# A change to a kernel

A Trainium2 kernel in Tile. Each change is traced through the code before it is run; then its result is given, and at the end why.

## The inputs

From the reference program:

~~~python
kernel_name = 'mk_xattn_seq_d2_seqx_r4_f62b4f'
~~~

The reference program's inputs, by name, type and shape:

~~~text
x: float32 [8, 256, 512]
ctx_2048: float32 [8, 256, 512]
mask_1x1xSxS2_fc1: float32 [1, 1, 256, 256]
mask_Bx1xSxS2_ff1: float32 [8, 1, 256, 256]
L0_xattn_ln1_s: float32 [512]
L0_xattn_ln1_b: float32 [512]
L0_xattn_w_qkv: float32 [512, 1536]
L0_xattn_b_qkv: float32 [1536]
L0_xattn_w_ao: float32 [512, 512]
L0_xattn_b_ao: float32 [512]
L0_xattn_ln2_s: float32 [512]
L0_xattn_ln2_b: float32 [512]
L0_xattn_w_q: float32 [512, 512]
L0_xattn_b_q: float32 [512]
L0_xattn_w_kv: float32 [512, 1024]
L0_xattn_b_kv: float32 [1024]
L0_xattn_w_co: float32 [512, 512]
L0_xattn_b_co: float32 [512]
L0_xattn_ln3_s: float32 [512]
L0_xattn_ln3_b: float32 [512]
L0_xattn_w1: float32 [512, 2048]
L0_xattn_b1: float32 [2048]
L0_xattn_w2: float32 [2048, 512]
L0_xattn_b2: float32 [512]
L1_xattn_ln1_w: float32 [512]
L1_xattn_ln1_b: float32 [512]
L1_xattn_ln2_w: float32 [512]
L1_xattn_ln2_b: float32 [512]
L1_xattn_maa_x: float32 [512]
L1_xattn_maa_w1: float32 [512, 160]
L1_xattn_maa_w2: float32 [5, 32, 512]
L1_xattn_maa_stack: float32 [1, 5, 512]
L1_xattn_time_decay: float32 [512]
L1_xattn_td_w1: float32 [512, 64]
L1_xattn_td_w2: float32 [64, 512]
L1_xattn_u: float32 [32, 16, 1]
L1_xattn_Wr: float32 [512, 512]
L1_xattn_Wk: float32 [512, 512]
L1_xattn_Wv: float32 [512, 512]
L1_xattn_Wg: float32 [512, 512]
L1_xattn_Wo: float32 [512, 512]
L1_xattn_gn_w: float32 [512]
L1_xattn_gn_b: float32 [512]
L1_xattn_ffn_maa_k: float32 [512]
L1_xattn_ffn_maa_r: float32 [512]
L1_xattn_Wfk: float32 [512, 512]
L1_xattn_Wfr: float32 [512, 512]
L1_xattn_Wfv: float32 [512, 512]
~~~

## The kernel

This version passes the check below. Parts that the changes do not touch are left out, as marked.

~~~python
from contextlib import ExitStack, nullcontext
import concourse.bass as bass
import concourse.tile as tile
from concourse import mybir
from concourse._compat import with_exitstack
F32 = mybir.dt.float32
F32R = mybir.dt.float32r
AF = mybir.ActivationFunctionType
ALU = mybir.AluOpType
AX = mybir.AxisListType
PSUM = bass.MemoryType.PSUM
DRAM = bass.MemoryType.DRAM
I32 = mybir.dt.int32
P = 128
D = 512
KC = 4
T = 256
EPS = 1e-5
CV = {}
_at = 0
for _n, _w in (
    ("ln1s", 4), ("ln1b", 4), ("bqkv", 12), ("ln2s", 4), ("ln2b", 4), ("bq", 4), ("bkv", 8),
    ("ln3s", 4), ("ln3b", 4), ("b1", 16), ("n1w", 4), ("n1b", 4), ("n2w", 4), ("n2b", 4),
    ("maax", 4), ("stack", 20), ("fmk", 4), ("fmr", 4), ("gnw", 4), ("gnb", 4),
):
    CV[_n] = (_at, _w)
    _at += _w
NCV = _at
RV = {n: i for i, n in enumerate(("bao", "bco", "b2", "td"))}
def slots(text):
    r = {}
    for item in text.split():
        name, at = item.split(":")
        r[name] = []
        for part in at.split(","):
            lo, _, hi = part.partition("-")
            r[name] += [f"{lo[0]}{i}" for i in range(int(lo[1:]), int((hi or lo)[1:]) + 1)]
    return r
SLOTS = {
    "attn": slots(
        "x:a0,a1 xr:a2 y:a3 u:a4-a7 s:a8-a11 v:a12,a13 ch:a14 cl:a15 stk:a16-a21 "
        "w:a16-a23 w1:d1,d3 e:b0-b3 pt:a22-a25 rb:b9 mc:d0,d1 mn:d2,d3 row:b8 sums:c0 mx:c1 rs_:c2 rsp:c3 cp:c4,c6"
    ),
    "mlp": slots("w:a8-a11 x:a0,a1 xr:a2 y:a3 u:a4-a7 hf:a12,a13 hid:a16-a23 row:b8"),
    "time": slots(
        "w:a24,a25 x:a0 xs:a4-a7 y:a3 s:a8-a11 m2h:d0 m2g:a14,a15 n:b0,b1 d2:b9 m1:d1 xn:d2 xa:d3,a13 xb:d5 "
        "in:a16-a19 ob:a12 vm:a20,a21 r0t:a22 sts:a23 on_:a2 "
        "ks:b2,b3 X:a24,a25 A:a1 sq:b8 cm:c2 gr:c3 dts:c6 s0t:c7"
    ),
    "chan": slots(
        "w:a6,a7 yn:a0,d1 g:d3 x4:a14 x5:a15 s:a8-a11,a3,a13 xs:a4,a5 kk:a6,a7 rr:b0,b1 kf:d0,d2"
    ),
}
SEQ = (
    "a0 b0 a1 e0 c0 b1 a2 e1 c1 d0 b2 a3 e2 c2 d1 b3 a4 e3 c3 d2 b4 a5 e4 c4 d3 b5 a6 e5 c5 d4 b6 a7 e6 c6 b7 "
    "e7 p0 o0 p1 t0 o1 d5 c7 p2 k0 r0 t1 v0 o2 p3 k1 r1 d6 t2 v1 o3 p4 k2 r2 t3 v2 o4 p5 k3 r3 d7 "
    "t4 v3 o5 p6 k4 r4 t5 v4 o6 p7 k5 r5 t6 v5 o7 k6 r6 t7 v6 k7 r7 v7"
)
BANKS = {
    "attn": slots("mm:k0,k1 sc:k2,k3 tr:k4,k5 cx:k6,k7"),
    "mlp": slots("tp:k4,k5 o:k0-k3 out:k6,k7"),
    "time": slots("tp:k2,k3 o:k0,k1 lo:k4 wtp:k5 up:k6,k7"),
    "chan": slots("tp:k2,k4 o:k5 o2:k1,k3,k0"),
}
AT = {
    "a": -0.5, "b": -8.75, "e": 1.8, "c": -9.5, "d": -9.3,
    "t": 6.5, "v": 7.65, "o": 5.8, "p": 4.9, "k": 7.05, "r": 7.2,
}
PACE = 1000
def r32(ap):
    return ap.bitcast(F32)
@with_exitstack
def block_kernel(ctx: ExitStack, tc: tile.TileContext, a: dict, out: bass.AP):
    nc = tc.nc
    NB = out.shape[0]
    V, S, G, TE = nc.vector, nc.scalar, nc.gpsimd, nc.tensor
    const = ctx.enter_context(tc.tile_pool(name="const", bufs=1))
    dram = ctx.enter_context(tc.tile_pool(name="dram", bufs=1, space=DRAM))
    wpool = ctx.enter_context(tc.tile_pool(name="w", bufs=4))
    wst = ctx.enter_context(tc.tile_pool(name="wst", bufs=2))
    wk = ctx.enter_context(tc.tile_pool(name="wk", bufs=1))
    psp = ctx.enter_context(tc.tile_pool(name="ps", bufs=1, space=PSUM))
    w = wst.tile([P, D], F32, name="w")
    nc.sync.dma_start(out=w[:, 0:P], in_=a["ident"])
    identr = const.tile([P, P], F32R, name="ident")
    V.tensor_copy(identr, w[:, 0:P])
    ident = r32(identr)
    cv = const.tile([P, NCV], F32, name="cv")
    nc.sync.dma_start(out=cv, in_=a["cvec"])
    pm = const.tile([P, 4], F32, name="pm")
    nc.sync.dma_start(out=pm, in_=a["pmask"])
    hl = const.tile([P, 2], F32, name="hl")
    nc.sync.dma_start(out=hl, in_=a["hilo"])
    pick = const.tile([8, P], F32R, name="pick")
    w = wst.tile([P, D], F32, name="w")
    nc.sync.dma_start(out=w[0:8, 0:P], in_=a["pick"])
    V.tensor_copy(pick, w[0:8, 0:P])
    nhalf = const.tile([P, 2], F32, name="nhalf")
    G.memset(nhalf, -0.5)
    def c(name, i):
        at, _ = CV[name]
        return cv[:, at + i : at + i + 1]
    phase, turn = [""], {}
    def wt(name, shape, dt=F32):
        tag = name
        if name in SLOTS[phase[0]]:
            tags = SLOTS[phase[0]][name]
            i = turn.get((phase[0], name), 0)
            turn[phase[0], name] = i + 1
            tag = tags[i % len(tags)]
        return wk.tile(shape, dt, name=name, tag=tag)
    def bank(kind, shape):
        kind = {"attn": {"tp": "mm", "o": "mm", "out": "mm"}, "time": {"mp": "tp"}}.get(phase[0], {}).get(kind, kind)
        tags = BANKS[phase[0]][kind]
        i = turn.get((phase[0], kind, "bank"), 0)
        turn[phase[0], kind, "bank"] = i + 1
        return psp.tile(shape, F32, name=kind, tag=tags[i % len(tags)])
    def load_row(name, tag="row"):
        t = wt(tag, [P, D])
        nc.sync.dma_start(out=t, in_=a["rvec"][RV[name] : RV[name] + 1, :].broadcast_to([P, D]))
        return t
    def centred(w, n, m=None):
        m = wt("cm", [P, n]) if m is None else m
        w3 = w.rearrange("p (h j) -> p h j", j=16)
        V.tensor_reduce(m, w3, AX.X, ALU.add)
        V.scalar_tensor_tensor(w3, m.unsqueeze(2).broadcast_to([P, n, 16]), -1.0 / 16.0, w3, ALU.mult, ALU.add)
    def load_unit(src, tag="w", centre=False, heads=False):
        hi, lo = wpool.tile([P, KC, D], F32R, name="whi"), wpool.tile([P, KC, D], F32R, name="wlo")
        n = 2 if SLOTS[phase[0]][tag][0][0] == "a" else 1
        for k in range(0, KC, n):
            w = wt(tag, [P, n, D])
            if heads:
                for i in range(4):
                    nc.sync.dma_start(out=w[32 * i : 32 * i + 32, 0, :], in_=src[P * i + 32 * k : P * i + 32 * k + 32, :])
            else:
                nc.sync.dma_start(out=w, in_=src[k * P : (k + n) * P, :].rearrange("(k p) d -> p k d", p=P))
            if centre:
                centred(w.rearrange("p k d -> p (k d)"), n * 32)
            S.copy(hi[:, k : k + n, :], w)
            V.tensor_tensor(lo[:, k : k + n, :], w, r32(hi[:, k : k + n, :]), ALU.subtract)
        return hi, lo
    def by_heads(name, i):
        t = wt("cp", [P, KC])
        for hm in range(4):
            for hc in range(4):
                nc.sync.dma_start(out=t[32 * hc : 32 * hc + 32, hm : hm + 1], in_=c(name, i + hc)[32 * hm : 32 * hm + 32, :])
        return t
    latest = [None]
    def mm3(o, ah, al, bh, bl, first, last):
        TE.matmul(o, ah, bh, start=first, stop=False)
        TE.matmul(o, ah, bl, start=False, stop=False)
        latest[0] = TE.matmul(o, al, bh, start=False, stop=last)
    def layernorm(x, xn=None, act=False):
        st = wt("st", [P, 2, 6])
        mv = wt("mv", [P, 2, 2])
        for t in range(2):
            V.bn_stats(st[:, t, :], x[:, t, :])
            V.bn_aggr(mv[:, t, :], st[:, t, :])
        rstd = wt("rstd", [P, 2])
        G.tensor_scalar(rstd, mv[:, :, 1], EPS, None, ALU.add)
        G.tensor_tensor(rstd, rstd, nhalf, ALU.pow)
        xn = x if xn is None else xn
        if act:
            nm = wt("nm", [P, 2])
            S.activation(nm, mv[:, :, 0], AF.Copy, scale=-1.0)
            for t in range(2):
                S.activation(nm[:, t : t + 1], nm[:, t : t + 1], AF.Copy, scale=rstd[:, t : t + 1])
                S.activation(xn[:, t, :], x[:, t, :], AF.Identity, bias=nm[:, t : t + 1], scale=rstd[:, t : t + 1])
            return xn
        for t in range(2):
            V.tensor_scalar(xn[:, t, :], x[:, t, :], mv[:, t, 0:1], rstd[:, t : t + 1], ALU.subtract, ALU.mult)
        return xn
    def to_t(xn, emit, kind="tp", behind=nullcontext):
        for k2 in range(2):
            tp = bank(kind, [P, 2, T])
            for kk in range(2):
                for t in range(2):
                    with behind():
                        latest[0] = TE.transpose(tp[:, kk, t * P : (t + 1) * P], xn[t][:, (2 * k2 + kk) * P : (2 * k2 + kk + 1) * P], ident)
            emit(k2, tp)
    def both(x):
        return [x[:, t, :] for t in range(2)]
    def split(y, eng=None, tag="s"):
        hi = wt(tag, [P, KC, T], F32R)
        lo = wt(tag, [P, KC, T], F32R)
        S.copy(hi, y)
        (eng or V).tensor_tensor(lo, y, r32(hi), ALU.subtract)
        return hi, lo
    def split_t(x, tag="s"):
        hi = wt(tag, [P, KC, T], F32R)
        lo = wt(tag, [P, KC, T], F32R)
        def emit(k2, tp):
            sl = slice(2 * k2, 2 * k2 + 2)
            S.copy(hi[:, sl, :], tp)
            V.tensor_tensor(lo[:, sl, :], tp, r32(hi[:, sl, :]), ALU.subtract)
        to_t(both(x), emit)
        return hi, lo
    def affine_t(xn, y, sname, bname):
        def emit(k2, tp):
            for kk in range(2):
                k = 2 * k2 + kk
                S.activation(y[:, k, :], tp[:, kk, :], AF.Identity, bias=c(bname, k), scale=c(sname, k))
        to_t(both(xn), emit)
        return y
    def ln_t(x, sname, bname):
        return split(affine_t(layernorm(x), wt("y", [P, KC, T]), sname, bname), G, "u")
    def proj_t(w, xt, emit, kind="o", noc=4, pairs=False):
        (wh, wl), (xh, xl) = w, xt
        for o2 in range(noc // 2):
            o = bank(kind, [P, 2, T])
            for oo in range(2):
                oc = 2 * o2 + oo
                cs = slice(oc * P, (oc + 1) * P)
                for k in range(KC):
                    mm3(o[:, oo, :], wh[:, k, cs], wl[:, k, cs], xh[:, k, :], xl[:, k, :], k == 0, k == KC - 1)
                if not pairs:
                    emit(oc, o[:, oo, :])
            if pairs:
                emit(slice(2 * o2, 2 * o2 + 2), o)
    def proj_n(ws, xts, emit, kind="o"):
        for t in range(2):
            ts = slice(t * P, (t + 1) * P)
            o = bank(kind, [P, D])
            n = len(ws)
            for u in range(n):
                (wh, wl), (xh, xl) = ws[u], xts[u]
                for k in range(KC):
                    mm3(o, xh[:, k, ts], xl[:, k, ts], wh[:, k, :], wl[:, k, :], u == 0 and k == 0, u == n - 1 and k == KC - 1)
            emit(t, o)
    def tok(ap):
        return ap.rearrange("(t p) d -> p t d", p=P)
    def load_x(src, tag):
        x = wt(tag, [P, 2, D])
        nc.sync.dma_start(out=x, in_=tok(src))
        return x
    def add_row(x, r):
        for t in range(2):
            G.tensor_tensor(x[:, t, :], x[:, t, :], r, ALU.add)
    def residual_out(ws, xts, base, dst):
        proj_n(ws, xts, lambda t, o: V.tensor_tensor(base[:, t, :], o, base[:, t, :], ALU.add), "out")
        nc.sync.dma_start(out=tok(dst), in_=base)
    def dtile(name, shape):
        return dram.tile(shape, F32, name=name)
    def mask_terms(src):
        m = wst.tile([P, D], F32, name="w").rearrange("p (t k) -> p t k", t=2)
        nc.sync.dma_start(out=m, in_=src.rearrange("(t p) k -> p t k", p=P))
        mc = wt("mc", [P, 2, T])
        mn = wt("mn", [P, 2, T])
        G.tensor_scalar(mc, m, -1.0 / (32.0 ** 0.5), None, ALU.mult)
        G.tensor_scalar(mn, m, 1.0, -10000.0, ALU.subtract, ALU.mult)
        return mc, mn
    def qk_t(w, xt, bname, b0):
        hi = wt("s", [P, KC, T], F32R)
        lo = wt("s", [P, KC, T], F32R)
        def emit(oc, o):
            S.activation(hi[:, oc, :], o, AF.Identity, bias=c(bname, b0 + oc))
            V.scalar_tensor_tensor(lo[:, oc, :], o, c(bname, b0 + oc), r32(hi[:, oc, :]), ALU.add, ALU.subtract)
        proj_t(w, xt, emit)
        return hi, lo
    def v_n(w, xt):
        v = wt("v", [P, 2, D])
        proj_n([w], [xt], lambda t, o: S.copy(v[:, t, :], o))
        return v
    def stack(q, k):
        qs, ks = [], []
        for hm in range(4):
            for t, parts, got in ((q, (0, 0, 1, 1), qs), (k, (0, 1, 0, 1), ks)):
                d = wt("stk", [P, KC, T], F32R)
                for i, part in enumerate(parts):
                    nc.sync.dma_start(out=r32(d)[32 * i : 32 * i + 32], in_=r32(t[part])[32 * hm : 32 * hm + 32])
                got.append(d)
        return qs, ks
    def attend(qs, ks, v, mc, mn, cp):
        hi = wt("ch", [P, KC, T], F32R)
        lo = wt("cl", [P, KC, T], F32R)
        for h2 in range(2):
            cx = bank("cx", [P, 2, T])
# ... lines 278 to 302 left out
                def product(kk, hc):
                    h = 4 * hc + hm
                    return TE.matmul(cx[32 * hc : 32 * hc + 32, kk2, :], v[:, kk, 32 * h : 32 * h + 32], pts[hc][:, kk, :], start=kk == 0, stop=kk == 1)
# ... lines 306 to 335 left out
    x2 = [dtile(f"x2_{b}", [T, D]) for b in range(NB)]
    x2p = [dtile(f"x2p_{b}", [T, D]) for b in range(NB)]
    x3 = [dtile(f"x3_{b}", [T, D]) for b in range(NB)]
    x5 = [dtile(f"x5_{b}", [T, D]) for b in range(NB)]
    gt = [dtile(f"gt_{b}", [P, KC, T]) for b in range(NB)]
    yg = [dtile(f"yg_{b}", [T, D]) for b in range(NB)]
    W = {}
    class SelfAttention:
        slots = "attn"
        def a(self, b, _):
            x = load_x(a["x"][b], "x")
            if b == 0:
                for i, n in enumerate(("q", "k", "v")):
                    W[0, n] = load_unit(a["wqkv"][:, i * D : (i + 1) * D])
                W["mask"] = mask_terms(a["smask"][0, 0])
            return ln_t(x, "ln1s", "ln1b")
        def b(self, b, xt):
            q = qk_t(W[0, "q"], xt, "bqkv", 0)
            k = qk_t(W[0, "k"], xt, "bqkv", 4)
            s = stack(q, k)
            return s, v_n(W[0, "v"], xt)
        def c(self, b, got):
            if b == 0:
                W[0, "o"] = load_unit(a["wao"], "w1", heads=True)
                W[0, "cp"] = by_heads("bqkv", 8)
            s, v = got
            return attend(*s, v, *W["mask"], W[0, "cp"])
        def d(self, b, cx):
            if b == 0:
                W[0, "row"] = load_row("bao")
            x = load_x(a["x"][b], "xr")
            add_row(x, W[0, "row"])
            residual_out([W[0, "o"]], [cx], x, x1[b])
    class CrossAttention:
        slots = "attn"
        def a(self, b, _):
            if b == 0:
                W[1, "k"] = load_unit(a["wkv"][:, 0:D], "w1")
                W[1, "v"] = load_unit(a["wkv"][:, D : 2 * D], "w1")
                W[1, "q"] = load_unit(a["wq"], "w1")
            et = split_t(load_x(a["ctx"][b], "x"), "u")
            return et, ln_t(load_x(x1[b], "x"), "ln2s", "ln2b")
        def b(self, b, got):
            et, xt = got
            mask = mask_terms(a["cmask"][b, 0])
            k = qk_t(W[1, "k"], et, "bkv", 0)
            v = v_n(W[1, "v"], et)
            q = qk_t(W[1, "q"], xt, "bq", 0)
            return mask, stack(q, k), v
        def c(self, b, got):
            if b == 0:
                W[1, "o"] = load_unit(a["wco"], "w1", heads=True)
                W[1, "cp"] = by_heads("bkv", 4)
            mask, s, v = got
            return attend(*s, v, *mask, W[1, "cp"])
        def d(self, b, cx):
            if b == 0:
                W[1, "row"] = load_row("bco")
            x = load_x(x1[b], "xr")
            add_row(x, W[1, "row"])
            residual_out([W[1, "o"]], [cx], x, x2[b])
    class Mlp:
        slots = "mlp"
        def __init__(self, half):
            self.half = half
        def a(self, b, _):
            h0 = self.half * 1024
            if b == 0:
                self.w1 = [load_unit(a["w1"][:, h0 + u * D : h0 + (u + 1) * D]) for u in range(2)]
            return ln_t(load_x(x2[b], "x"), "ln3s", "ln3b")
        def b(self, b, xt):
            return xt
        def c(self, b, xt):
            h0 = self.half * 1024
            if b == 0:
                self.w2 = [load_unit(a["w2"][h0 + u * D : h0 + (u + 1) * D, :]) for u in range(2)]
            hs = []
            for u in range(2):
                hf = wt("hf", [P, KC, T])
                hh = wt("hid", [P, KC, T], F32R)
                hl = wt("hid", [P, KC, T], F32R)
                def emit(oc, o):
                    S.activation(hf[:, oc, :], o, AF.Gelu_apprx_tanh, bias=c("b1", self.half * 8 + u * 4 + oc))
                    V.tensor_copy(hh[:, oc, :], hf[:, oc, :])
                    V.tensor_tensor(hl[:, oc, :], hf[:, oc, :], r32(hh[:, oc, :]), ALU.subtract)
                proj_t(self.w1[u], xt, emit)
                hs.append((hh, hl))
            return hs
        def d(self, b, hs):
            x = load_x((x2p if self.half else x2)[b], "xr")
            if self.half == 0:
                if b == 0:
                    self.row = load_row("b2")
                add_row(x, self.row)
            residual_out(self.w2, hs, x, x2p[b] if self.half == 0 else x3[b])
    last = [None]
    def behind():
        return nullcontext() if last[0] is None else tc.issue_after(last[0].ins)
    def shifted(xc, st, b, sx):
        G.tensor_tensor(sx[:, :, 1:], xc[:, :, : T - 1], xc[:, :, 1:], ALU.subtract)
        G.tensor_tensor(sx[:, :, 0:1], st[:, :, b : b + 1], xc[:, :, 0:1], ALU.subtract)
        return sx
    def heads(ap):
        return ap.rearrange("p t (h j) -> p (t h) j", j=16)
    def to_dram(src, dst, t):
        nc.sync.dma_start(out=dst[:, t * P : (t + 1) * P, :].rearrange("e p d -> p e d"), in_=src.rearrange("p (e d) -> p e d", e=8))
    def staged(shape):
        return wst.tile(shape, F32, name="w")
    class TimeMix:
        slots = "time"
        def a(self, b, _):
            if b == 0:
                for n in "gkvr":
                    W[n] = load_unit(a["w" + n], centre=n == "v")
                W["st1"] = wt("st1", [P, KC, NB])
                nc.sync.dma_start(out=W["st1"], in_=a["st1"])
                self.weights()
                ones5 = wt("n", [P, 5, 32])
                G.memset(ones5, 0.0)
                G.memset(ones5[:, :, 0:2], 1.0)
                self.xn = wt("xn", [P, 5, 4, 32], F32R)
                S.copy(self.xn[:, :, 3, :], ones5)
            xc = affine_t(layernorm(load_x(x3[b], "x"), act=True), wt("xs", [P, KC, T]), "n1w", "n1b")
            sx = shifted(xc, W["st1"], b, wt("xs", [P, KC, T]))
            xn = self.xn
            xs_ = [wt("xa", [P, 4, T], F32R), wt("xb", [P, 1, T], F32R)]
            for t in range(2):
                ts = slice(t * P, (t + 1) * P)
                lo_ps = bank("lo", [P, 160])
                for k in range(KC):
                    TE.matmul(lo_ps, xc[:, k, ts], W["m1"][:, k, :], start=k == 0, stop=False)
                for k in range(KC):
                    TE.matmul(lo_ps, sx[:, k, ts], W["m1x"][:, k, :], start=False, stop=k == KC - 1)
                tf = lo_ps.rearrange("p (f j) -> p f j", f=5)
                S.activation(tf, tf, AF.Tanh)
                S.copy(xn[:, :, 0, :], tf)
                S.copy(xn[:, :, 1, :], tf)
                V.tensor_tensor(xn[:, :, 2, :], tf, r32(xn[:, :, 0, :]), ALU.subtract)
                for i, (f0, n) in enumerate(((0, 4), (4, 1))):
                    tp = bank("lo", [P, n, P])
                    for ff in range(n):
                        TE.transpose(tp[:, ff, :].bitcast(F32R), xn[:, f0 + ff].rearrange("p r j -> p (r j)"), identr)
                    S.copy(xs_[i][:, :, ts], tp)
            return xc, sx, xs_
        def weights(self):
            md = wt("m1", [P, KC, 384])
            W["m1"], W["m1x"], W["d1"] = md[:, :, 0:160], md[:, :, 160:320], md[:, :, 320:384]
            nc.sync.dma_start(out=W["m1"], in_=a["maa1"].rearrange("(k p) n -> p k n", p=P))
            nc.sync.dma_start(out=W["d1"], in_=a["td1"].rearrange("(k p) n -> p k n", p=P))
            for k in range(KC):
                V.tensor_scalar(W["m1x"][:, k, :], W["m1"][:, k, :], c("maax", k), None, ALU.mult)
            W["m2"] = []
            for g in range(3):
                w2 = wt(("m2h", "m2g", "m2g")[g], [P, (1, 2, 2)[g], D], F32R)
                for i in range((1, 2, 2)[g]):
                    f = (0, 1, 3)[g] + i
                    W["m2"].append(w2[:, i, :])
                    w = wst.tile([P, D], F32, name="w")
                    G.memset(w, 0.0)
                    for r in range(3):
                        nc.sync.dma_start(out=w[32 * r : 32 * r + 32, :], in_=a["maa2"][32 * f : 32 * f + 32, :])
                    for r in range(2):
                        nc.sync.dma_start(out=w[96 + r : 97 + r, :], in_=a["stackr"][f : f + 1, :])
                    S.copy(w2[:, i, :], w)
                    wl = wst.tile([P, D], F32, name="w")
                    V.tensor_tensor(wl, w, r32(w2[:, i, :]), ALU.subtract)
                    V.tensor_scalar(w2[:, i, :], r32(w2[:, i, :]), hl[:, 0:1], None, ALU.mult)
                    V.scalar_tensor_tensor(w2[:, i, :], wl, hl[:, 1:2], r32(w2[:, i, :]), ALU.mult, ALU.add)
            W["d2"] = wt("d2", [P, D])
            nc.sync.dma_start(out=W["d2"][0:64, :], in_=a["td2"])
            nc.sync.dma_start(out=W["d2"][64:65, :], in_=a["rvec"][RV["td"] : RV["td"] + 1, :])
            W["ubc"] = wt("ubc", [P, 64])
            nc.sync.dma_start(out=W["ubc"], in_=a["ubc"])
        def mixed(self, got, f, emit):
            xc, sx, xs_ = got
            for k2 in range(2):
                mp = bank("mp", [P, 2, T])
                for kk in range(2):
                    cs = slice((2 * k2 + kk) * P, (2 * k2 + kk + 1) * P)
                    TE.matmul(mp[:, kk, :], W["m2"][f][:, cs], xs_[f // 4][:, f % 4, :], start=True, stop=True)
                ks = slice(2 * k2, 2 * k2 + 2)
                V.tensor_tensor(mp, mp, sx[:, ks, :], ALU.mult)
                emit(ks, mp, xc[:, ks, :])
        def mixed_split(self, got, f):
            hi = wt("s", [P, KC, T], F32R)
            lo = wt("s", [P, KC, T], F32R)
            def emit(ks, mp, xc):
                V.tensor_tensor(mp, mp, xc, ALU.add)
                S.copy(hi[:, ks, :], mp)
                V.tensor_tensor(lo[:, ks, :], mp, r32(hi[:, ks, :]), ALU.subtract)
            self.mixed(got, f, emit)
            return hi, lo
        def project(self, got, f, name, b):
            dst = dtile(f"{name}_{b}", [8, T, 64])
            def emit(t, o):
                n = wt("n", [P, D])
                S.copy(n, o)
                to_dram(n, dst, t)
            proj_n([W[name]], [self.mixed_split(got, f)], emit)
            return dst
        def b(self, b, got):
            def emit_g(ks, o):
                th = wt("n", [P, 2, T])
                S.activation(th, o, AF.Tanh, scale=0.5)
                V.scalar_tensor_tensor(th, th, 1.0, o, ALU.add, ALU.mult)
                nc.sync.dma_start(out=gt[b][:, ks, :], in_=th)
            proj_t(W["g"], self.mixed_split(got, 4), emit_g, pairs=True)
            return got, self.project(got, 0, "k", b)
        def e(self, b, got):
# ... lines 545 to 565 left out
            return rd, kd, vd, wd
        def n_tile(self, src, t, name=None):
            n_ = wt(name, [P, D]) if name else staged([P, D])
            nc.sync.dma_start(out=n_.rearrange("p (e d) -> p e d", e=8), in_=src[:, t * P : (t + 1) * P, :].rearrange("e p d -> p e d"))
            return n_
        def c(self, b, got):
            rd, kd, vd, wd = got
            def from_dram(src):
                d_ = wt("in", [P, 16, 64])
                nc.sync.dma_start(out=d_, in_=src.rearrange("e (c t) d -> (e c) t d", t=16))
                return d_
# ... lines 577 to 582 left out
            A = wt("A", [P, 16, 16, 4])
            def part(t, s_, dims):
                return bass.AP(A.tensor, A.offset + 64 * t + 4 * s_, [A.ap[0], *dims])
            X = wt("X", [P, 1024])
# ... lines 587 to 590 left out
            for m in (1, 2, 4, 8):
                nb = 8 // m
                R, K, Wd = (z.rearrange("p (n u) d -> p n u d", n=nb) for z in (rb, kb, wb))
                if m < 4:
                    for i in range(m):
                        X = wt("X", [P, 1024])[:, 0:512]
# ... lines 597 to 603 left out
                else:
                    ni = 16 // m
                    for n in range(nb):
                        for i in range(0, m, ni):
                            t0, s0 = (2 * n + 1) * m + i, 2 * n * m
                            X = wt("X", [P, 1024])
# ... lines 610 to 622 left out
            for t in range(16):
                n = t + 1
                Y = wt("X", [P, 1024])[:, : 64 * n] if t else ob[:, 0, :]
# ... lines 626 to 631 left out
                if t:
                    V.tensor_reduce(ob[:, t, :], Y.rearrange("p (d s) -> p d s", s=n), AX.X, ALU.add)
            def back(src, name):
                dst = dtile(f"{name}_{b}", [8, T, 64])
                nc.sync.dma_start(out=dst.rearrange("e (c t) d -> (e c) t d", t=16), in_=src)
                return dst
# ... lines 638 to 640 left out
        def d(self, b, got):
# ... lines 642 to 654 left out
            ks = [self.n_tile(ksd, t, "ks") for t in range(2)]
# ... lines 656 to 690 left out
            for q in range(4):
# ... lines 692 to 701 left out
                for par in range(2):
                    V.scalar_tensor_tensor(ov, op.rearrange("p t g j c -> p (t g) j c")[:, :, :, par], pm[:, 2 + par : 3 + par], ov, ALU.mult, ALU.add)
            oh = heads(o)
            gn = bank("up", [P, 3, 64])
            for t in range(2):
                sq = wt("sq", [P, D])
                S.activation(sq, o[:, t, :], AF.Square)
                V.tensor_reduce(gn[:, 0, 32 * t : 32 * t + 32], sq.rearrange("p (h j) -> p h j", j=16), AX.X, ALU.add)
            r = rsqrt(gn)
            V.tensor_tensor(oh, oh, r.unsqueeze(2).broadcast_to([P, 64, 16]), ALU.mult)
            nc.sync.dma_start(out=tok(yg[b]), in_=o)
    def rsqrt(gn):
        h, v, y = (gn[:, i, :] for i in range(3))
        r = wt("gr", [P, 64])
        V.tensor_scalar(v, h, 1.0 / 16.0, EPS, ALU.mult, ALU.add)
        V.tensor_scalar(h, v, -0.5, None, ALU.mult)
        V.tensor_scalar(y.bitcast(I32), v.bitcast(I32), 1, None, ALU.logical_shift_right)
        V.tensor_scalar(r.bitcast(I32), y.bitcast(I32), -1.0, 1597463007.0, ALU.mult, ALU.add)
        for i in range(3):
            V.tensor_tensor(y, h, r, ALU.mult)
            V.tensor_tensor(y, y, r, ALU.mult)
            V.scalar_tensor_tensor(v if i == 2 else r, y, 1.5, r, ALU.add, ALU.mult)
        return v
    def in_turn(unit):
        with behind():
            unit()
        last[0] = latest[0]
    def scaled(tp, k2, nm):
        for kk in range(2):
            k = 2 * k2 + kk
            S.activation(tp[:, kk, :], tp[:, kk, :], AF.Identity, bias=c(nm + "b", k), scale=c(nm + "w", k))
        return slice(2 * k2, 2 * k2 + 2)
    def parts():
        return wt("s", [P, KC, T], F32R), wt("s", [P, KC, T], F32R)
    def split_ps(hl_, ks, ps):
        S.copy(hl_[0][:, ks, :], ps)
        V.tensor_tensor(hl_[1][:, ks, :], ps, r32(hl_[0][:, ks, :]), ALU.subtract)
    class ChannelMix:
        slots = "chan"
        def __init__(self):
            self.yt, self.xr, self.xk, self.rr, self.kk = ({} for _ in range(5))
        def p(self, b):
            if b == 0:
                for n in ("o", "fk", "fr", "fv"):
                    W[n] = load_unit(a["w" + n])
                W["st0"] = wt("st0", [P, KC, NB])
                nc.sync.dma_start(out=W["st0"], in_=a["st0"])
            yn = wt("yn", [P, 2, D])
            nc.sync.dma_start(out=yn, in_=tok(yg[b]))
            g = wt("g", [P, KC, T])
            nc.sync.dma_start(out=g, in_=gt[b])
            self.yt[b] = yt = parts()
            def gated(k2, tp):
                ks = scaled(tp, k2, "gn")
                V.scalar_tensor_tensor(tp, tp, 0.5, g[:, ks, :], ALU.mult, ALU.mult)
                split_ps(yt, ks, tp)
            to_t(both(yn), gated)
        def o(self, b):
            x4 = load_x(x3[b], "x4")
            in_turn(lambda: proj_n([W["o"]], [self.yt.pop(b)], lambda t, o: V.tensor_tensor(x4[:, t, :], o, x4[:, t, :], ALU.add), "o2"))
            self.yn = layernorm(x4, wt("yn", [P, 2, D]), act=True)
            nc.sync.dma_start(out=tok(x5[b]), in_=x4)
        def t(self, b):
            self.xr[b], self.xk[b] = xr, xk = parts(), parts()
            def mixes(k2, tp):
                ks = scaled(tp, k2, "n2")
                both_ = wt("xs", [P, 2, 2, T])
                xc, sx = both_[:, 0], both_[:, 1]
                S.copy(xc, tp)
                V.tensor_tensor(sx[:, :, 1:], tp[:, :, : T - 1], xc[:, :, 1:], ALU.subtract)
                V.tensor_tensor(sx[:, :, 0:1], W["st0"][:, ks, b : b + 1], tp[:, :, 0:1], ALU.subtract)
                for nm, y, hl_ in (("fmr", bank("o", [P, 2, T]), xr), ("fmk", tp, xk)):
                    for kk in range(2):
                        V.scalar_tensor_tensor(y[:, kk, :], sx[:, kk, :], c(nm, 2 * k2 + kk), tp[:, kk, :], ALU.mult, ALU.add)
                    split_ps(hl_, ks, y)
            in_turn(lambda: to_t(both(self.yn), mixes))
        def r(self, b):
            self.rr[b] = rr = [wt("rr", [P, D]) for t in range(2)]
            in_turn(lambda: proj_n([W["fr"]], [self.xr.pop(b)], lambda t, o: S.activation(rr[t], o, AF.Tanh, scale=0.5), "o2"))
        def k(self, b):
            kh = wt("kk", [P, KC, T], F32R)
            kl = wt("kk", [P, KC, T], F32R)
            self.kk[b] = kh, kl
            def emit3(ks, o):
                kf = wt("kf", [P, 2, T])
                S.activation(kf, o, AF.Relu)
                V.scalar_tensor_tensor(o, o, 0.0, kf, ALU.max, ALU.mult)
                S.copy(kh[:, ks, :], o)
                V.tensor_tensor(kl[:, ks, :], o, r32(kh[:, ks, :]), ALU.subtract)
            in_turn(lambda: proj_t(W["fk"], self.xk.pop(b), emit3, "o2", pairs=True))
        def v(self, b):
            rr, x4 = self.rr.pop(b), load_x(x5[b], "x5")
            def emit4(t, o):
                V.scalar_tensor_tensor(o, rr[t], 1.0, o, ALU.add, ALU.mult)
                V.scalar_tensor_tensor(x4[:, t, :], o, 0.5, x4[:, t, :], ALU.mult, ALU.add)
            in_turn(lambda: proj_n([W["fv"]], [self.kk.pop(b)], emit4, "o2"))
            nc.sync.dma_start(out=tok(out[b]), in_=x4)
    jobs = [(ph, b) for ph in (SelfAttention(), CrossAttention(), Mlp(0), Mlp(1)) for b in range(NB)]
    tm, cm = TimeMix(), ChannelMix()
    got = {}
    def run(ph, stage, b, key):
        phase[0] = ph.slots
        got[key] = getattr(ph, stage)(b, got.get(key))
    seq = SEQ.split()
    def mix(n):
        for _ in range(min(n, len(seq))):
            stage, b = seq[0][0], int(seq.pop(0)[1:])
            if not base:
                base.append(tc.cur_priority)
            with tc.high_priority(tc.cur_priority - base[0] - int(PACE * (b + AT[stage]))):
                if stage in "potrkv":
                    phase[0] = cm.slots
                    getattr(cm, stage)(b)
                else:
                    run(tm, stage, b, ("t", b))
    base = []
    for i in range(-2, len(jobs) + 1):
        for stage, j in (("c", i), ("d", i - 1), ("b", i + 1), ("a", i + 2)):
            if 0 <= j < len(jobs):
                ph, b = jobs[j]
                run(ph, stage, b, j)
        if i >= len(jobs) - 2:
            mix(1 + (i == len(jobs) - 1))
    mix(len(seq))
def _arrays(inp):
    import numpy as np
# ... lines 828 to 831 left out
    cvec = np.concatenate(
        [cols(v) for v in (
            l0("ln1_s"), l0("ln1_b"), l0("b_qkv"), l0("ln2_s"), l0("ln2_b"), l0("b_q"), l0("b_kv"),
            l0("ln3_s"), l0("ln3_b"), l0("b1"), l1("ln1_w"), l1("ln1_b"), l1("ln2_w"), l1("ln2_b"),
            l1("maa_x"), l1("maa_stack"), l1("ffn_maa_k"), l1("ffn_maa_r"), l1("gn_w"), l1("gn_b"),
        )], axis=1)
    rvec = np.stack([l0("b_ao"), l0("b_co"), l0("b2"), l1("time_decay")])
    p = np.arange(P)
    pmask = np.stack([(p // 16) % 2 == 0, (p // 16) % 2 == 1, (p // 16) % 2 == 0, (p // 16) % 2 == 1], 1).astype(np.float32)
    pick = (np.arange(8)[:, None] % 4 == p[None, :] // 32).astype(np.float32)
    bmask = (p[:, None] % 32 // 8 == np.arange(32)[None, :] // 8).astype(np.float32)
    hi = (p < 32) | ((p >= 64) & (p < 97))
    ctx = f["ctx_2048"]
    nb = ctx.shape[0]
    st = lambda i: ctx[:, i, :].reshape(nb, KC, P).transpose(2, 1, 0)
    r = {
        "x": f["x"], "ctx": ctx, "smask": f["mask_1x1xSxS2_fc1"], "cmask": f["mask_Bx1xSxS2_ff1"],
        "ident": np.eye(P, dtype=np.float32), "cvec": cvec, "rvec": rvec, "pmask": pmask, "pick": pick, "bmask": bmask, "hilo": np.stack([hi, ~hi], 1).astype(np.float32), "stackr": l1("maa_stack").reshape(5, D),
        "wqkv": l0("w_qkv"), "wao": l0("w_ao"), "wq": l0("w_q"), "wkv": l0("w_kv"), "wco": l0("w_co"),
        "w1": l0("w1"), "w2": l0("w2"),
# ... lines 852 to 857 left out
def kernel(**inputs):
# ... lines 859 to 863 left out
    args = {k: nc.dram_tensor(f"in_{k}", v.shape, mybir.dt.from_np(v.dtype), kind="ExternalInput").ap() for k, v in arrays.items()}
    shape = np.shape(inputs["x"])
    out = nc.dram_tensor("out_0", shape, F32, kind="ExternalOutput").ap()
# ... lines 867 to 871 left out
~~~

## The check

Each version is built for the chip and then run in the instruction-level simulator with its race detector on. The run must end, and the outputs must be finite and agree with the reference within bounds. A version can fail by a data race, a semaphore race, a deadlock, NaN or inf, wrong values, a read of memory that it has not written, or a refusal by the build. The simulator fills memory that was never written with NaN and refuses most reads of bytes that still belong to an earlier tile. Tile gives a tile its slot at its first write; tiles of one tag take their slots in the order in which the code first writes them, while other ready work may be reordered; a deadlock over slots is found when the kernel is built.

## Change 1, to the kernel above

~~~diff
--- before.py
+++ after.py
@@ -41,31 +41,36 @@
         "x:a0,a1 xr:a2 y:a3 u:a4-a7 s:a8-a11 v:a12,a13 ch:a14 cl:a15 stk:a16-a21 "
         "w:a16-a23 w1:d1,d3 e:b0-b3 pt:a22-a25 rb:b9 mc:d0,d1 mn:d2,d3 row:b8 sums:c0 mx:c1 rs_:c2 rsp:c3 cp:c4,c6"
     ),
-    "mlp": slots("w:a8-a11 x:a0,a1 xr:a2 y:a3 u:a4-a7 hf:a12,a13 hid:a16-a23 row:b8"),
+    "mlp": slots("w:a8-a11 x:a0,a1 xr:b2,b3 y:a3 u:a4-a7 hid:a16-a23 row:b8 ps:a24,a25 ph:a12,a13 pl:a14,a15"),
+    "mlp2": slots("x:a0 xr:b0,b1 y:a3 u:a4-a7 hid:a8-a11,a13,d3"),
     "time": slots(
         "w:a24,a25 x:a0 xs:a4-a7 y:a3 s:a8-a11 m2h:d0 m2g:a14,a15 n:b0,b1 d2:b9 m1:d1 xn:d2 xa:d3,a13 xb:d5 "
         "in:a16-a19 ob:a12 vm:a20,a21 r0t:a22 sts:a23 on_:a2 "
-        "ks:b2,b3 X:a24,a25 A:a1 sq:b8 cm:c2 gr:c3 dts:c6 s0t:c7"
+        "ks:b2,b3 X:a24,a25 A:a1 sq:b2,b3 cm:c2 gr:c3 dts:c6 s0t:c7"
     ),
     "chan": slots(
-        "w:a6,a7 yn:a0,d1 g:d3 x4:a14 x5:a15 s:a8-a11,a3,a13 xs:a4,a5 kk:a6,a7 rr:b0,b1 kf:d0,d2"
+        "yn:a0,d1 g:d3 x4:a14 x5:a15 s:a8-a11,a3,a13 xs:a4,a5 kk:a6,a7 rr:b0,b1 kf:d0,d2"
     ),
 }
 SEQ = (
-    "a0 b0 a1 e0 c0 b1 a2 e1 c1 d0 b2 a3 e2 c2 d1 b3 a4 e3 c3 d2 b4 a5 e4 c4 d3 b5 a6 e5 c5 d4 b6 a7 e6 c6 b7 "
-    "e7 p0 o0 p1 t0 o1 d5 c7 p2 k0 r0 t1 v0 o2 p3 k1 r1 d6 t2 v1 o3 p4 k2 r2 t3 v2 o4 p5 k3 r3 d7 "
-    "t4 v3 o5 p6 k4 r4 t5 v4 o6 p7 k5 r5 t6 v5 o7 k6 r6 t7 v6 k7 r7 v7"
+    "a0 b0 a1 e0 c0 b1 a2 e1 c1 d0 b2 a3 e2 c2 d1 b3 e3 f4 f5 h4 c3 d2 f6 h5 f7 h6 i4 h7 i5 j4 i6 j5 d3 i7 j6 a4 b4 j7 a5 e4 c4 b5 "
+    "a6 e5 c5 d4 b6 a7 e6 c6 d5 b7 e7 p0 o0 p1 t0 o1 p2 k0 r0 t1 v0 o2 c7 p3 k1 r1 t2 v1 o3 p4 k2 r2 d6 t3 v2 o4 p5 k3 r3 "
+    "t4 v3 o5 p6 k4 r4 d7 t5 v4 o6 p7 k5 r5 t6 v5 o7 k6 r6 t7 v6 k7 r7 v7"
 )
+FIRST = 4
 BANKS = {
     "attn": slots("mm:k0,k1 sc:k2,k3 tr:k4,k5 cx:k6,k7"),
     "mlp": slots("tp:k4,k5 o:k0-k3 out:k6,k7"),
+    "mlp2": slots("tp:k4 o:k0-k3"),
     "time": slots("tp:k2,k3 o:k0,k1 lo:k4 wtp:k5 up:k6,k7"),
     "chan": slots("tp:k2,k4 o:k5 o2:k1,k3,k0"),
 }
 AT = {
     "a": -0.5, "b": -8.75, "e": 1.8, "c": -9.5, "d": -9.3,
-    "t": 6.5, "v": 7.65, "o": 5.8, "p": 4.9, "k": 7.05, "r": 7.2,
+    "f": 2.0, "h": 4.2, "i": 6.0, "j": 8.2,
+    "t": 16.5, "v": 17.65, "o": 15.8, "p": 14.9, "k": 17.05, "r": 17.2,
 }
+LATER = {"a": 10, "b": 10, "e": 10}
 PACE = 1000
 def r32(ap):
     return ap.bitcast(F32)
@@ -110,7 +115,7 @@
             tag = tags[i % len(tags)]
         return wk.tile(shape, dt, name=name, tag=tag)
     def bank(kind, shape):
-        kind = {"attn": {"tp": "mm", "o": "mm", "out": "mm"}, "time": {"mp": "tp"}}.get(phase[0], {}).get(kind, kind)
+        kind = {"attn": {"tp": "mm", "o": "mm", "out": "mm"}, "mlp2": {"out": "o"}, "time": {"mp": "tp"}}.get(phase[0], {}).get(kind, kind)
         tags = BANKS[phase[0]][kind]
         i = turn.get((phase[0], kind, "bank"), 0)
         turn[phase[0], kind, "bank"] = i + 1
@@ -124,8 +129,25 @@
         w3 = w.rearrange("p (h j) -> p h j", j=16)
         V.tensor_reduce(m, w3, AX.X, ALU.add)
         V.scalar_tensor_tensor(w3, m.unsqueeze(2).broadcast_to([P, n, 16]), -1.0 / 16.0, w3, ALU.mult, ALU.add)
-    def load_unit(src, tag="w", centre=False, heads=False):
+    kept = {}
+    def keep(name, k, n, hi, lo):
+        if name not in kept:
+            kept[name] = dtile(f"{name}_hi", [P, KC, D]), dtile(f"{name}_lo", [P, KC, D])
+        for dst, part in zip(kept[name], (hi, lo)):
+            nc.sync.dma_start(out=dst[:, k : k + n, :], in_=r32(part))
+    def split_ahead(name, src, k):
+        w, hi, lo = wt("ps", [P, 2, D]), wt("ph", [P, 2, D], F32R), wt("pl", [P, 2, D], F32R)
+        nc.sync.dma_start(out=w, in_=src[k * P : (k + 2) * P, :].rearrange("(k p) d -> p k d", p=P))
+        S.copy(hi, w)
+        V.tensor_tensor(lo, w, r32(hi), ALU.subtract)
+        keep(name, k, 2, hi, lo)
+    def load_unit(src, tag="w", centre=False, heads=False, name=None):
         hi, lo = wpool.tile([P, KC, D], F32R, name="whi"), wpool.tile([P, KC, D], F32R, name="wlo")
+        if name in kept:
+            for k in range(0, KC, 2):
+                for part, src_ in zip((hi, lo), kept[name]):
+                    nc.sync.dma_start(out=r32(part[:, k : k + 2, :]), in_=src_[:, k : k + 2, :])
+            return hi, lo
         n = 2 if SLOTS[phase[0]][tag][0][0] == "a" else 1
         for k in range(0, KC, n):
             w = wt(tag, [P, n, D])
@@ -138,6 +160,8 @@
                 centred(w.rearrange("p k d -> p (k d)"), n * 32)
             S.copy(hi[:, k : k + n, :], w)
             V.tensor_tensor(lo[:, k : k + n, :], w, r32(hi[:, k : k + n, :]), ALU.subtract)
+            if name:
+                keep(name, k, n, hi[:, k : k + n, :], lo[:, k : k + n, :])
         return hi, lo
     def by_heads(name, i):
         t = wt("cp", [P, KC])
@@ -145,6 +169,8 @@
             for hc in range(4):
                 nc.sync.dma_start(out=t[32 * hc : 32 * hc + 32, hm : hm + 1], in_=c(name, i + hc)[32 * hm : 32 * hm + 32, :])
         return t
+    def dtile(name, shape):
+        return dram.tile(shape, F32, name=name)
     latest = [None]
     def mm3(o, ah, al, bh, bl, first, last):
         TE.matmul(o, ah, bh, start=first, stop=False)
@@ -186,6 +212,9 @@
         S.copy(hi, y)
         (eng or V).tensor_tensor(lo, y, r32(hi), ALU.subtract)
         return hi, lo
+    def split_ps(hl_, ks, ps):
+        S.copy(hl_[0][:, ks, :], ps)
+        V.tensor_tensor(hl_[1][:, ks, :], ps, r32(hl_[0][:, ks, :]), ALU.subtract)
     def split_t(x, tag="s"):
         hi = wt(tag, [P, KC, T], F32R)
         lo = wt(tag, [P, KC, T], F32R)
@@ -202,8 +231,8 @@
                 S.activation(y[:, k, :], tp[:, kk, :], AF.Identity, bias=c(bname, k), scale=c(sname, k))
         to_t(both(xn), emit)
         return y
-    def ln_t(x, sname, bname):
-        return split(affine_t(layernorm(x), wt("y", [P, KC, T]), sname, bname), G, "u")
+    def ln_t(x, sname, bname, act=False):
+        return split(affine_t(layernorm(x, act=act), wt("y", [P, KC, T]), sname, bname), G, "u")
     def proj_t(w, xt, emit, kind="o", noc=4, pairs=False):
         (wh, wl), (xh, xl) = w, xt
         for o2 in range(noc // 2):
@@ -239,8 +268,6 @@
     def residual_out(ws, xts, base, dst):
         proj_n(ws, xts, lambda t, o: V.tensor_tensor(base[:, t, :], o, base[:, t, :], ALU.add), "out")
         nc.sync.dma_start(out=tok(dst), in_=base)
-    def dtile(name, shape):
-        return dram.tile(shape, F32, name=name)
     def mask_terms(src):
         m = wst.tile([P, D], F32, name="w").rearrange("p (t k) -> p t k", t=2)
         nc.sync.dma_start(out=m, in_=src.rearrange("(t p) k -> p t k", p=P))
@@ -395,39 +422,51 @@
             add_row(x, W[1, "row"])
             residual_out([W[1, "o"]], [cx], x, x2[b])
     class Mlp:
-        slots = "mlp"
-        def __init__(self, half):
-            self.half = half
+        def __init__(self, half, first):
+            self.half, self.first = half, first
+            self.slots = "mlp2" if first else "mlp"
         def a(self, b, _):
             h0 = self.half * 1024
-            if b == 0:
-                self.w1 = [load_unit(a["w1"][:, h0 + u * D : h0 + (u + 1) * D]) for u in range(2)]
-            return ln_t(load_x(x2[b], "x"), "ln3s", "ln3b")
+            if b == self.first:
+                self.w1 = [load_unit(a["w1"][:, h0 + u * D : h0 + (u + 1) * D], name=f"w1_{self.half}{u}") for u in range(2)]
+            return ln_t(load_x(x2[b], "x"), "ln3s", "ln3b", act=self.first > 0)
         def b(self, b, xt):
             return xt
         def c(self, b, xt):
             h0 = self.half * 1024
-            if b == 0:
-                self.w2 = [load_unit(a["w2"][h0 + u * D : h0 + (u + 1) * D, :]) for u in range(2)]
+            if b == self.first:
+                self.w2 = [load_unit(a["w2"][h0 + u * D : h0 + (u + 1) * D, :], name=f"w2_{self.half}{u}") for u in range(2)]
+            elif not self.first:
+                ahead = [(n, k) for n in ("o", "fk", "fr", "fv") for k in (0, 2)]
+                at = 3 * self.half + b - 1
+                for n, k in ahead[8 * at // 6 : 8 * (at + 1) // 6]:
+                    split_ahead("w" + n, a["w" + n], k)
             hs = []
             for u in range(2):
-                hf = wt("hf", [P, KC, T])
                 hh = wt("hid", [P, KC, T], F32R)
                 hl = wt("hid", [P, KC, T], F32R)
-                def emit(oc, o):
-                    S.activation(hf[:, oc, :], o, AF.Gelu_apprx_tanh, bias=c("b1", self.half * 8 + u * 4 + oc))
-                    V.tensor_copy(hh[:, oc, :], hf[:, oc, :])
-                    V.tensor_tensor(hl[:, oc, :], hf[:, oc, :], r32(hh[:, oc, :]), ALU.subtract)
-                proj_t(self.w1[u], xt, emit)
+                def emit(ks, o):
+                    for oo in range(2):
+                        S.activation(o[:, oo, :], o[:, oo, :], AF.Gelu_apprx_tanh, bias=c("b1", self.half * 8 + u * 4 + ks.start + oo))
+                    split_ps((hh, hl), ks, o)
+                proj_t(self.w1[u], xt, emit, pairs=True)
                 hs.append((hh, hl))
             return hs
         def d(self, b, hs):
-            x = load_x((x2p if self.half else x2)[b], "xr")
-            if self.half == 0:
-                if b == 0:
-                    self.row = load_row("b2")
-                add_row(x, self.row)
-            residual_out(self.w2, hs, x, x2p[b] if self.half == 0 else x3[b])
+            if self.half == 0 and b == 0:
+                W["row"] = load_row("b2")
+            src, dst = (x2p, x3) if self.half else (x2, x2p)
+            def emit(t, o):
+                ts = slice(t * P, (t + 1) * P)
+                V.tensor_tensor(xr[t], o, xr[t], ALU.add)
+                nc.sync.dma_start(out=dst[b][ts, :], in_=xr[t])
+            xr = []
+            for t in range(2):
+                xr.append(wt("xr", [P, D]))
+                nc.sync.dma_start(out=xr[t], in_=src[b][t * P : (t + 1) * P, :])
+                if self.half == 0:
+                    G.tensor_tensor(xr[t], xr[t], W["row"], ALU.add)
+            proj_n(self.w2, hs, emit, "out")
     last = [None]
     def behind():
         return nullcontext() if last[0] is None else tc.issue_after(last[0].ins)
@@ -444,9 +483,13 @@
     class TimeMix:
         slots = "time"
         def a(self, b, _):
+            def load_four():
+                for n in "gkvr":
+                    W[n] = load_unit(a["w" + n], centre=n == "v", name="w" + n)
+            if b == FIRST:
+                load_four()
             if b == 0:
-                for n in "gkvr":
-                    W[n] = load_unit(a["w" + n], centre=n == "v")
+                load_four()
                 W["st1"] = wt("st1", [P, KC, NB])
                 nc.sync.dma_start(out=W["st1"], in_=a["st1"])
                 self.weights()
@@ -733,9 +776,6 @@
         return slice(2 * k2, 2 * k2 + 2)
     def parts():
         return wt("s", [P, KC, T], F32R), wt("s", [P, KC, T], F32R)
-    def split_ps(hl_, ks, ps):
-        S.copy(hl_[0][:, ks, :], ps)
-        V.tensor_tensor(hl_[1][:, ks, :], ps, r32(hl_[0][:, ks, :]), ALU.subtract)
     class ChannelMix:
         slots = "chan"
         def __init__(self):
@@ -743,7 +783,7 @@
         def p(self, b):
             if b == 0:
                 for n in ("o", "fk", "fr", "fv"):
-                    W[n] = load_unit(a["w" + n])
+                    W[n] = load_unit(a["w" + n], name="w" + n)
                 W["st0"] = wt("st0", [P, KC, NB])
                 nc.sync.dma_start(out=W["st0"], in_=a["st0"])
             yn = wt("yn", [P, 2, D])
@@ -796,7 +836,8 @@
                 V.scalar_tensor_tensor(x4[:, t, :], o, 0.5, x4[:, t, :], ALU.mult, ALU.add)
             in_turn(lambda: proj_n([W["fv"]], [self.kk.pop(b)], emit4, "o2"))
             nc.sync.dma_start(out=tok(out[b]), in_=x4)
-    jobs = [(ph, b) for ph in (SelfAttention(), CrossAttention(), Mlp(0), Mlp(1)) for b in range(NB)]
+    ml = [[Mlp(half, first) for half in range(2)] for first in (0, FIRST)]
+    jobs = [(ph, b) for ph in (SelfAttention(), CrossAttention()) for b in range(NB)] + [(ph, b) for ph in ml[0] for b in range(FIRST)]
     tm, cm = TimeMix(), ChannelMix()
     got = {}
     def run(ph, stage, b, key):
@@ -808,10 +849,15 @@
             stage, b = seq[0][0], int(seq.pop(0)[1:])
             if not base:
                 base.append(tc.cur_priority)
-            with tc.high_priority(tc.cur_priority - base[0] - int(PACE * (b + AT[stage]))):
+            at = b + AT[stage] + (LATER.get(stage, 0) if b >= FIRST else 0)
+            with tc.high_priority(tc.cur_priority - base[0] - int(PACE * at)):
                 if stage in "potrkv":
                     phase[0] = cm.slots
                     getattr(cm, stage)(b)
+                elif stage in "fhij":
+                    ph = ml[1][stage in "ij"]
+                    for st in "a" if stage in "fi" else "cd":
+                        run(ph, st, b, (stage in "ij", b))
                 else:
                     run(tm, stage, b, ("t", b))
     base = []
~~~

### Trace

**Step 1. The hunks in order.**
- SLOTS: `mlp` gets `xr:b2,b3`, `ps`, `ph`, `pl` and loses `hf`. New `mlp2` has `x:a0 xr:b0,b1 y:a3 u:a4-a7 hid:a8-a11,a13,d3`. Time `sq` moves from b8 to b2,b3, and chan loses `w`.
- SEQ, FIRST, BANKS (`mlp2`: tp k4, o k0-k3), AT, LATER: stages f, h, i, j run the MLP halves for b 4..7 inside the mix.
- `bank` maps `mlp2` "out" to "o".
- `keep`, `split_ahead`, `load_unit(name=...)`: split weights are stored to DRAM and reloaded.
- `dtile`, `split_ps` are moved. `ln_t` gets `act`.
- Mlp: `first`, GELU in PSUM, paired banks, per-t `xr`.
- TimeMix.a: `load_four` at b 0 and at b 4. ChannelMix.p: named loads.
- Jobs and `mix`: the first MLP instances do b 0..3.

**Step 2. Are the kept weights written before they are read?** w1 and w2 units are named `w1_00`..`w2_11` and kept by `ml[0]` at b 0; `ml[1]` asks for the same names at b 4. "wg","wk","wv","wr" are kept at a0, `wv` after `centred`. For `wo`, `wfk`, `wfr`, `wfv`, `at = 3 * self.half + b - 1` runs 0..5 for b 1..3. The bounds `8*at//6` are 0,1,2,4,5,6,8, so all eight pieces are covered. DRAM tiles are tracked like others. No missing writer. `mlp2` and chan have no `w` tag, yet the early `return hi, lo` precedes `SLOTS[phase[0]][tag]`.

**Step 3. Operands and sizes.** The GELU activation writes fp32 PSUM in place, which ScalarE may do. `split_ps` reads PSUM on ScalarE and VectorE with one PSUM input. `ks.start + oo` gives columns 0..3. `ps`, `ph`, `pl` are [P,2,512], 4 KiB, as is [P,4,256]. `xr` at [P,512] is 2 KiB, the size of the other b tiles. Nothing here is refused.

**Step 4. Does b8 survive?** `W["row"]` is loaded in `mlp` at half 0, b 0, and read up to h7. `sq` has left b8, so no other time tile asks for it.

**Step 5. The weight pool.** `wpool` has bufs 4, so whi and wlo hold four units each. Units by code order in the mix: g,k,v,r (a0); w1_00,w1_01 (f4); w2_00,w2_01 (h4); w1_10,w1_11 (i4); w2_10,w2_11 (j4); g,k,v,r (a4); o,fk,fr,fv (p0).
- f4, h4: b3 and e3 are coded earlier, so the four slots free.
- i4 is coded before h7, whose c stage reads w1_00,w1_01. The w1_10 load must be delayed past h7. i4 itself uses x, y, u and bank k4, besides the layernorm's small tiles; h7 uses `hid`, o banks and `u` of f7. u indices: f4 a4,a5; f5 a6,a7; f6 a4,a5; f7 a6,a7; i4 a4,a5 (released by h6). h7 needs nothing from i4. This closes.
- j4 loads w2_1x after h7's d. It closes too.

**Step 6. The order `j6 a4 b4 j7`.** a4 loads g,k,v,r while all four slots hold w1_10,w1_11,w2_10,w2_11. Their last readers are all in j7: c reads `self.w1[u]`, d reads `self.w2`. b4 is coded before j7 and multiplies with W["g"] and W["k"]. Can j7 finish without anything b4 must write first?

**Step 7. Banks of j7.** Each `mlp2` c takes four o banks (two units, two pairs) and d takes two: six per job. Seven jobs come before j7 (h4..h7, j4..j6), so 42 banks are used and 42 % 4 = 2. j7 gets u=0: k2,k3; u=1: k0,k1; d: k2,k3.
b4 takes: mixed f=4 in k2,k3; `proj_t(W["g"])` in two banks, k0 and k1; mixed f=0 in k2,k3; `proj_n([W["k"]])` in k0 and k1 again.

**Step 8. Following the release.** The u=0 matmuls of j7 read w1_10 into k2,k3. Those banks follow b4's mixed tiles, which need `m2` and `xs_` but no weight unit. The four `s` tiles of b4 are the four distinct tags a8-a11, so both mixed products can drain. Therefore w1_10 can be released and g can load. A first suspicion that g itself never loads is therefore wrong.

k is the second unit and needs a second slot. The candidates:
- w1_11 is read by j7's u=1 matmuls in k0 and k1. Tiles of one tag are first written in code order, so these come after b4's `proj_n([W["k"]])` tiles in k0 and k1. Those first writes read W["k"], which has no slot.
- w2_10 and w2_11 are read by j7's d; w2_11 needs u=1's `hid` tiles, hence the same u=1 matmuls, while w2_10 needs only u=0's `hid` tiles.

So: k load → release of w1_11 → j7 u=1 matmul → bank k0 after b4's k product → k load. The loop is closed if w2_10 stays held too, which step 9 bears on.

**Step 9. A second loop for confirmation.** `hid` has six tags and each c takes four: 28 % 6 = 4, so j7 takes a13, d3, a8, a9. a8 and a9 are among b4's `s` tiles: the g parts can free theirs, the k parts cannot without k. d3 is also in `xa:d3,a13`: a0..a3 used four, so a4's xa is d3. It lives to e4, which is coded after j7 and, through `e(self, b, got)` (left out), presumably reads `xs_` for f 1..3. That step leans on unseen lines; step 8 does so only for w2_10.

**Step 10. Does the passing hand-over have the same shape?** At a0 the load also precedes the last jobs. But b0 is coded after the last c, and only d(last) follows, on banks k6,k7. There g and k take the w1 slots, freed by code before b0. The new sequence puts j7's c as well as its d behind b4, and on shared banks k0-k3. Priorities such as `LATER` change the choice among ready work, not the order within a tag.

**Step 11. Remaining places.** xs of a4 takes a4,a5 (8 % 4 = 0), last read by j6, coded before; a5 takes a6,a7 after j7. `xr` b0,b1 alternates with `n`. p0 comes after e7, so all four units can free. Only a4/b4/j7 fails.

**Step 12. Weighing.** No wrong data is seen ahead of it. The circular wait over whi/wlo slots, banks k0,k1 and d3 does not depend on timing, so it should surface at build time when the slots are scheduled. The forecast is a deadlock.

Verdict before the run: it deadlocks (chance of passing: 10 in 100).

### Result

The version deadlocked.

~~~text
DeadlockException: Deadlock detected!
Tile s0t_13746 (needed by I-13747, InstDMACopy from kernel.py::696) is waiting for a slot of tag 'c7' of pool 'wk' (bufs=1); all of that tag's slots are held by s0t_12925.
Tile dts_13743 (needed by I-13744, InstMemset from kernel.py::693) is waiting for a slot of tag 'c6' of pool 'wk' (bufs=1); all of that tag's slots are held by dts_12922.
Tile whi_14364 (needed by I-14366, InstDMACopy from kernel.py::149) is waiting for a slot of tag 'whi' (without tag= or offset=, a tile's tag is its name) of pool 'w' (bufs=4); all of that tag's slots are held by whi_11536, whi_11552, whi_11568, whi_11590.
Tile wlo_14365 (needed by I-14367, InstDMACopy from kernel.py::149) is waiting for a slot of tag 'wlo' (without tag= or offset=, a tile's tag is its name) of pool 'w' (bufs=4); all of that tag's slots are held by wlo_11537, wlo_11553, wlo_11569, wlo_11591.
Tile lo_12144 (needed by I-12145, InstMatmult from kernel.py::520) is waiting for a slot of tag 'k4' of pool 'ps' (bufs=1); all of that tag's slots are held by lo_12138.
Tile x_13413 (needed by I-13414, InstDMACopy from kernel.py::263) is waiting for a slot of tag 'a0' of pool 'wk' (bufs=1); all of that tag's slots are held by x_12592.
Tile pl_11771 (needed by I-11774, InstTensorTensor from kernel.py::142) is waiting for a slot of tag 'a14' of pool 'wk' (bufs=1); all of that tag's slots are held by m2g_11628.
Tile xa_12123 (needed by I-12143, InstTensorCopy from kernel.py::521) is waiting for a slot of tag 'a13' of pool 'wk' (bufs=1); all of that tag's slots are held by ph_11780.
Tile pl_11781 (needed by I-11784, InstTensorTensor from kernel.py::142) is waiting for a slot of tag 'a15' of pool 'wk' (bufs=1); all of that tag's slots are held by m2g_11653.
Tile X_12371 (needed by I-12372, InstTensorTensor from kernel.py::631) is waiting for a slot of tag 'a24' of pool 'wk' (bufs=1); all of that tag's slots are held by ps_11769.
[cut]
~~~

## Trying a fix

The cut message says `pl_11771` waits for a14 under `m2g_11628` and `pl_11781` for a15 under `m2g_11653`. Jobs number 24, so a0 is coded at i = 22, before job 23's c. There `at` is 5 and `ahead[6:8]` gives two pieces. Their `pl` tiles need a14,a15, which `W["m2"]` holds for the whole time mix. Unfinished pieces keep `ps_11769` in a24, wanted by `X_12371`, and `ph_11780` in a13, wanted by `xa_12123`. The new `pl:a14,a15` with the six-way bound set this off. All eight pieces must be coded before a0: dividing by 5 ends at job 22, and also frees `ps` and `ph`, which another `pl` tag would not. Step 8's separate loop is real only if w2_10 stays held, through step 9's d3; coding j7 before a4 and b4 removes both.

~~~diff
--- before.py
+++ after.py
@@ -54,5 +54,5 @@
 }
 SEQ = (
-    "a0 b0 a1 e0 c0 b1 a2 e1 c1 d0 b2 a3 e2 c2 d1 b3 e3 f4 f5 h4 c3 d2 f6 h5 f7 h6 i4 h7 i5 j4 i6 j5 d3 i7 j6 a4 b4 j7 a5 e4 c4 b5 "
+    "a0 b0 a1 e0 c0 b1 a2 e1 c1 d0 b2 a3 e2 c2 d1 b3 e3 f4 f5 h4 c3 d2 f6 h5 f7 h6 i4 h7 i5 j4 i6 j5 d3 i7 j6 j7 a4 b4 a5 e4 c4 b5 "
     "a6 e5 c5 d4 b6 a7 e6 c6 d5 b7 e7 p0 o0 p1 t0 o1 p2 k0 r0 t1 v0 o2 c7 p3 k1 r1 t2 v1 o3 p4 k2 r2 d6 t3 v2 o4 p5 k3 r3 "
     "t4 v3 o5 p6 k4 r4 d7 t5 v4 o6 p7 k5 r5 t6 v5 o7 k6 r6 t7 v6 k7 r7 v7"
@@ -440,5 +440,5 @@
                 ahead = [(n, k) for n in ("o", "fk", "fr", "fv") for k in (0, 2)]
                 at = 3 * self.half + b - 1
-                for n, k in ahead[8 * at // 6 : 8 * (at + 1) // 6]:
+                for n, k in ahead[8 * at // 5 : 8 * (at + 1) // 5]:
                     split_ahead("w" + n, a["w" + n], k)
             hs = []
~~~

The bounds become 0,1,3,4,6,8,9, so jobs before a0 cover all eight pieces and job 23 gets an empty slice. With j7 first, its reads of all four units are coded before a4's reloads, and its banks and `hid` tiles before b4's. The i4 reload still precedes h7, but h7 needs nothing that waits for it. No tag or space total changes. Left-out lines of e, c and d may hide another lifetime, yet a pass is likelier. Chance of passing: 82 in 100.

The patched version passed the check.

The pass confirms both edits together; neither was tested alone, nor was the patched version run on a chip. So "Step 8's separate loop is real" rests on the recount and, for w2_10, on step 9. The remark on `ps` and `ph`, "which another `pl` tag would not", is false: a free `pl` tag would let each piece finish and release them. The patch cures the fault, giving up job 23's share of the splits and a4's place ahead of j7.

## Why change 1 failed

The rule is the stated slot order: on a tag with bufs=1 a tile waits until the earlier holder of its tag is released, and `m2g` is not released while `mixed` still has batches to serve. Before the change there was no `split_ahead`, and the `mlp` table used neither a14 nor a15, so the last MLP job could be coded after `a0` safely.

On a chip. The build stops while the instructions are being ordered, so no program exists and nothing reaches a chip.

The trace in hindsight. The forecast of a deadlock was right, but by another cause: step 8 blames `whi`/`wlo` and banks k0, k1 at `b4`/`j7`. Step 11, "Only a4/b4/j7 fails", is false: the `pl` pieces of half 1, b = 3 fail earlier. Step 2 ran the slices 0,1,2,4,5,6,8 correctly but did not ask where `a0` falls among them. Step 10 placed `a0` before the last jobs and did not apply that to `split_ahead`.

Step 8's cycle recounts (42 % 4 = 2), but it closes only with w2_10 held through step 9's d3, and no run showed it alone. The patched version does not have it, since `j7` now precedes `a4` and `b4`. Step 9 rested partly on left-out lines of `e`; the same order also puts j7's `hid` tiles ahead of a4's `xa`.

To carry over. When a change adds tiles to one phase on tags that a later phase keeps across its batches, list the code order at the overlap of the two phases and find each added tile that is coded after the long-lived holder's first write. Such a tile is safe only if nothing that the holder's release needs waits for it, directly or through the other tags that its unfinished work keeps. If something does, code the tile before the holder or give it another tag.
